# A change to a kernel

A Trainium2 kernel in raw Bass. Each change is traced through the code before it is run; then its result is given, and at the end why.

## The inputs

The reference program's inputs, by name, type and shape:

~~~text
x: float32 [4, 512, 128]
ctx_1024: float32 [4, 32, 128]
L0_xattn_Wq: float32 [128, 128]
L0_xattn_Wk: float32 [128, 128]
L0_xattn_Wv: float32 [128, 128]
L0_xattn_gru_wih: float32 [384, 128]
L0_xattn_gru_whh: float32 [384, 128]
L0_xattn_gru_bih: float32 [384]
L0_xattn_gru_bhh: float32 [384]
L0_xattn_slot_norm_w: float32 [128]
L0_xattn_input_norm_w: float32 [128]
L0_ffn_Wg: float32 [128, 8]
L0_ffn_W1: float32 [8, 128, 512]
L0_ffn_W2: float32 [8, 512, 128]
~~~

## The kernel

This version passes the check below. Parts that the changes do not touch are left out, as marked.

~~~python
import concourse.bass as bass
from concourse import mybir
from contextlib import ExitStack
def slot_attention_and_switch_ffn(
    nc: bass.Bass,
    x: bass.AP,
    ctx_in: bass.AP,
    Wq: bass.AP,
    Wk: bass.AP,
    Wv: bass.AP,
    wih: bass.AP,
    whh: bass.AP,
# ... lines 13 to 20 left out
):
# ... lines 22 to 27 left out
    P = 128
    B, N, D = x.shape
    M = ctx_in.shape[1]
    G3 = wih.shape[0]
    E = Wg.shape[1]
    H = W1.shape[2]
    CAP = N // E
    NG = 2
    BG = B // NG
    C = N // P
    CG = BG * C
# ... lines 39 to 46 stand in the diff
    EPS_LN = 1e-5
    SCALE = float(D) ** -0.5
    DROPPED = 1024.0
    ctx = ExitStack()
    with ctx:
        def sb(name, shape, dt=f32):
            return ctx.enter_context(nc.sbuf_tensor(name, shape, dt))
        def sem(name):
            return ctx.enter_context(nc.semaphore(name))
        def sems(name, n):
            return [sem(f"{name}{i}") for i in range(n)]
        x_tok = sb("x_tok", [P, B * C, D])
        xn_tok = sb("xn_tok", [P, B * C, D])
# ... lines 60 to 73 stand in the diff
        Wg_t = sb("Wg_t", [P, E])
        Wg_c = sb("Wg_c", [P, E])
        WkvT = sb("WkvT", [P, 2, D])
# ... lines 77 to 92 stand in the diff
        pair_iota = sb("pair_iota", [P, NP])
        rev = sb("rev", [P, CG, E])
        mhalf = sb("mhalf", [P, B * C])
        stats = sb("stats", [P, B * C, 6])
        mv = sb("mv", [P, B * C, 2])
# ... lines 98 to 122 stand in the diff
        lsum = sb("lsum", [P, B * C])
        gate = sb("gate", [P, B * C])
        first = sb("first", [P, B * C, E])
        fmax = sb("fmax", [P, B * C])
# ... lines 127 to 130 left out
        slot0 = sb("slot0", [P, B * C])
        slot = sb("slot", [P, B * C])
        slot_r = sb("slot_r", [P, B * C], f32r)
# ... lines 134 to 140 stand in the diff
        xln = x_tok
        srow = h2
        hid = [a[:, :, :].rearrange("p b n -> p (b n)").rearrange("p (e j s) -> p e j s", e=2, j=J)
               for a in (r_b, z_b)]
        xe = q_b[:, :, :].rearrange("p b n -> p (b n)").rearrange("p (e b c) -> p e b c", e=E, b=B)
        oT = d_b
        res = h
        bank = [ctx.enter_context(nc.psum_tensor(f"bank{i}", [P, N], f32)) for i in range(8)]
        RB, ZB, HB, XB = ([bank[4 * g + k] for g in range(NG)] for k in range(4))
        tok_bank = [bank[0], bank[1], bank[4], bank[5]]
        row_bank = [bank[2], bank[3], bank[6], bank[7]]
        logit_bank = [bank[2], bank[7]]
        pos_bank = [bank[3], bank[6]]
        hid_bank = [bank[2], bank[3]]
        y_bank = [bank[6], bank[7]]
        back_bank = [bank[2], bank[3], bank[6], bank[7]]
        x_in = sems("x_in", B)
        ctx_in_s, wkv_in, wq_in, wih_in, whh_in = (sem(n) for n in ("ctx_ld", "wkv_ld", "wq_ld", "wih_ld", "whh_ld"))
# ... lines 159 to 172 stand in the diff
        lgP, lgs, lmx, dl, lx, ls, gt, fi, fm, mk, posP, mp, pr, so, sl, slr = (
            sem(n) for n in ("lgP", "lgs", "lmx", "dl", "lx", "ls", "gt", "fi", "fm", "mk", "posP", "mp",
                             "pr", "so", "sl", "slr"))
        dsp, xeP, xeC, srP, srC, cmb, hidP, hidC, yP, yh, yl, accP, oTs, backP, fin = (
            sem(n) for n in ("dsp", "xeP", "xeC", "srP", "srC", "cmb", "hidP", "hidC", "yP", "yh", "yl",
                             "accP", "oTs", "backP", "fin"))
        block = ctx.enter_context(nc.Block())
        def batch(g, i):
            return BG * g + i
        @block.sync
        def _(sp):
# ... lines 184 to 188 left out
            for b in range(B):
                sp.wait_ge(fin, (b + 1) * C)
                sp.dma_start(out[b].rearrange("(c p) d -> p c d", p=P),
                             res[:, b, :].rearrange("p (c d) -> p c d", d=D)).then_inc(out_done[b], 16)
# ... lines 193 to 195 left out
        def _(pool):
            nc.gpsimd.memset(ident[:, :], 0.0).then_inc(pool_set, 1)
            nc.gpsimd.memset(tri[:, :], 1.0).then_inc(pool_set, 1)
            pool.wait_ge(pool_set, 2)
            nc.gpsimd.affine_select(out=ident[:, :], in_=ident[:, :], compare_op=ALU.not_equal, fill=1.0,
                                    base=0, pattern=[[-1, P]], channel_multiplier=1).then_inc(pool_set, 1)
            nc.gpsimd.affine_select(out=tri[:, :], in_=tri[:, :], compare_op=ALU.is_gt, fill=0.0,
                                    base=0, pattern=[[1, P]], channel_multiplier=-1).then_inc(pool_set, 1)
            nc.gpsimd.iota(slot_iota[:, :], [[1, N]], base=0, channel_multiplier=0,
                           allow_small_or_imprecise_dtypes=True).then_inc(pool_set, 1)
            nc.gpsimd.iota(pair_iota[:, :], [[P, NP]], base=0, channel_multiplier=1,
# ... lines 207 to 215 stand in the diff
            pool.wait_ge(crho, 1)
            nc.gpsimd.tensor_tensor(rho_c[:, :], rho_c[:, :], mhalf[:, 0:1], ALU.pow).then_inc(crho, 1)
            for b in range(B):
                cs = slice(b * C, (b + 1) * C)
                pool.wait_ge(xmv, (b + 1) * C)
                nc.gpsimd.tensor_scalar(rstd[:, cs], mv[:, cs, 1], 1.0, EPS_LN, ALU.mult, ALU.add).then_inc(xrstd, 1)
                pool.wait_ge(xrstd, 2 * b + 1)
                nc.gpsimd.tensor_tensor(rstd[:, cs], rstd[:, cs], mhalf[:, 0:C], ALU.pow).then_inc(xrstd, 1)
            def rho_step(g, t):
                s = S[g]
                pool.wait_ge(s["msT"], t + 1)
# ... lines 227 to 247 stand in the diff
                pool.wait_ge(x2mv, (b + 1) * C)
                nc.gpsimd.tensor_scalar(rstd[:, cs], mv[:, cs, 1], 1.0, EPS_LN, ALU.mult, ALU.add).then_inc(x2rs, 1)
                pool.wait_ge(x2rs, 2 * b + 1)
                nc.gpsimd.tensor_tensor(rstd[:, cs], rstd[:, cs], mhalf[:, 0:C], ALU.pow).then_inc(x2rs, 1)
                pool.wait_ge(xhi, b + 1)
                nc.gpsimd.tensor_tensor(x_lo[:, cs, :], xln[:, cs, :], x_hi[:, cs, :].bitcast(f32),
                                        ALU.subtract).then_inc(xlo, 1)
        @block.scalar
        def _(act):
            act.dma_start(ctx_t[:, :], ctx_in.rearrange("b m d -> (b m) d")).then_inc(ctx_in_s, 16)
            act.dma_start(rows[0:3, :], bih.rearrange("(a d) -> a d", d=D)).then_inc(rows_in, 16)
            act.dma_start(rows[3:6, :], bhh.rearrange("(a d) -> a d", d=D)).then_inc(rows_in, 16)
            act.dma_start(rows[6:7, :], slot_w.rearrange("(a d) -> a d", d=D)).then_inc(rows_in, 16)
            act.dma_start(rows[7:8, :], input_w.rearrange("(a d) -> a d", d=D)).then_inc(rows_in, 16)
            act.dma_start(Wk_t[:, :], Wk).then_inc(wkv_in, 16)
            act.dma_start(Wv_t[:, :], Wv).then_inc(wkv_in, 16)
            act.dma_start(Wq_t[:, :], Wq).then_inc(wq_in, 16)
            act.dma_start(whh_t[:, :, :], whh.rearrange("(a p) d -> p a d", p=P)).then_inc(whh_in, 16)
            act.dma_start(wih_t[:, :, :], wih.rearrange("(a p) d -> p a d", p=P)).then_inc(wih_in, 16)
            act.dma_start(Wg_t[:, :], Wg).then_inc(wg_in, 16)
            act.wait_ge(wtr, 2)
            nc.scalar.activation(WkvT[:, :, :], bank[0][:, 0:2 * P].rearrange("p (a d) -> p a d", d=D),
                                 ACT.Copy).then_inc(wtr_c, 1)
            act.wait_ge(wtr, 3)
            nc.scalar.activation(whhT[:, :], bank[2][:, 0:G3], ACT.Copy).then_inc(wtr_c, 1)
            act.wait_ge(wtr, 4)
            nc.scalar.activation(wihT[:, :], bank[1][:, 0:G3], ACT.Copy).then_inc(wtr_c, 1)
            def square(g, i, t):
                s, b = S[g], batch(g, i)
                act.wait_ge(s["h_ready"], BG * t + i + 1)
                nc.scalar.activation(h2[:, b, :], h[:, b, :], ACT.Square).then_inc(s["sq"], 1)
            for b in range(B):
                act.wait_ge(xnT, b + 1)
                nc.scalar.activation(h[:, b, :], bank[4 + b][:, :], ACT.Copy).then_inc(S[b // BG]["h_ready"], 1)
                square(b // BG, b % BG, 0)
            for b in range(B):
                act.wait_ge(xTp, b + 1)
                nc.scalar.activation(xT[:, b, :], bank[4 + b][:, :], ACT.Copy).then_inc(xTc, 1)
            def exps(g, t):
                s = S[g]
# ... lines 288 to 298 stand in the diff
                nc.scalar.activation(z_b[:, b, :], ZB[g][:, :], ACT.Tanh, bias=half_b[:, 1:2],
                                     scale=0.5).then_inc(s["tz"], 1)
            def candidate(g, i, t):
                s, b, k = S[g], batch(g, i), BG * t + i + 1
                act.wait_ge(s["q2"], k)
                nc.scalar.activation(n_b[:, b, :], q_b[:, b, :], ACT.Tanh, bias=cols[:, 2:3]).then_inc(s["n"], 1)
# ... lines 305 to 333 stand in the diff
                    cs = slice(b * C, (b + 1) * C)
                    act.wait_ge(x2P, b + 1)
                    nc.scalar.activation(x2_tok[:, cs, :], tok_bank[b][:, :].rearrange("p (c d) -> p c d", d=D),
                                         ACT.Copy).then_inc(x2c, 1)
                    act.wait_ge(x2ln, (b + 1) * C)
                    nc.scalar.activation(x_hi[:, cs, :], xln[:, cs, :], ACT.Copy).then_inc(xhi, 1)
# ... lines 340 to 342 left out
            for b in range(B):
                act.wait_ge(xeP, b + 1)
                nc.scalar.activation(xe[:, :, b, :], tok_bank[b][:, :].rearrange("p (e c) -> p e c", c=CAP),
                                     ACT.Copy).then_inc(xeC, 1)
                act.wait_ge(srP, b + 1)
                nc.scalar.activation(srow[:, b, :], row_bank[b][:, :], ACT.Copy).then_inc(srC, 1)
            def gelu(k):
                for e in range(2):
                    for half in range(2):
                        n = (2 * k + e) * 2 + half
                        act.wait_ge(hidP, n + 1)
                        dst = hid[k % 2][:, e, 2 * half:2 * half + 2, :]
                        if k >= 2:
                            act.wait_ge(yP, k - 1)
                        nc.scalar.activation(dst, hid_bank[half][:, :].rearrange("p (a s) -> p a s", s=B * CAP),
                                             ACT.Gelu_apprx_tanh).then_inc(hidC, 1)
            def y_high(k):
# ... lines 360 to 362 left out
                nc.scalar.activation(y_hi[:, k % 2, :, :], y_bank[k % 2][:, :].rearrange("p (b d) -> p b d", d=D),
                                     ACT.Copy).then_inc(yh, 1)
# ... lines 365 to 369 left out
            for b in range(B):
                act.wait_ge(accP, NP - 1 + b + 1)
                nc.scalar.activation(oT[:, b, :], tok_bank[b][:, :], ACT.Copy).then_inc(oTs, 1)
        @block.vector
        def _(dve):
            v = nc.vector
            v.memset(mean_w[:, :], 1.0 / D).then_inc(dve_set, 1)
# ... lines 377 to 389 stand in the diff
            def x_stats(b):
                dve.wait_ge(x_in[b], 16)
                for c in range(b * C, (b + 1) * C):
# ... lines 393 to 396 left out
            def x_norm(b):
                dve.wait_ge(xrstd, 2 * b + 2)
                for c in range(b * C, (b + 1) * C):
                    v.tensor_scalar(xn_tok[:, c, :], x_tok[:, c, :], mv[:, c, 0:1], rstd[:, c:c + 1],
                                    ALU.subtract, ALU.mult).then_inc(xnorm, 1)
            x_stats(0)
            dve.wait_ge(crho, 2)
            v.tensor_scalar(ctx_n[:, :], ctx_t[:, :], rho_c[:, 0:1], None, ALU.mult).then_inc(cnorm, 1)
# ... lines 405 to 407 left out
            v.tensor_copy(cols[:, :], bank[3][:, 0:8]).then_inc(m_c, 1)
            dve.wait_ge(m_c, 1)
            v.tensor_tensor(half_b[:, :], cols[:, 0:2], cols[:, 3:5], ALU.add).then_inc(m_c, 1)
            dve.wait_ge(wtr, 2)
            v.tensor_scalar(PnT[:, :], bank[3][:, 0:P], cols[:, 7:8], None, ALU.mult).then_inc(m_c, 1)
            dve.wait_ge(m_c, 3)
# ... lines 414 to 453 stand in the diff
                dve.wait_ge(s["denc"], t + 1)
# ... lines 455 to 464 stand in the diff
                v.scalar_tensor_tensor(out=q_b[:, b, :], in0=HB[g][:, :], scalar=cols[:, 5:6], in1=r_b[:, b, :],
                                       op0=ALU.add, op1=ALU.mult).then_inc(s["q"], 1)
                dve.wait_ge(s["q"], k)
                dve.wait_ge(s["xn"], k)
                v.tensor_tensor(q_b[:, b, :], q_b[:, b, :], XB[g][:, :], ALU.add).then_inc(s["q2"], 1)
# ... lines 470 to 510 stand in the diff
                dve.wait_ge(x2c, b + 1)
                for c in range(b * C, (b + 1) * C):
                    v.bn_stats(stats[:, c, :], x2_tok[:, c, :]).then_inc(x2st, 1)
# ... lines 514 to 516 left out
            def x2_norm(b):
                dve.wait_ge(x2rs, 2 * b + 2)
                for c in range(b * C, (b + 1) * C):
                    v.tensor_scalar(xln[:, c, :], x2_tok[:, c, :], mv[:, c, 0:1], rstd[:, c:c + 1],
                                    ALU.subtract, ALU.mult).then_inc(x2ln, 1)
            def route(g):
                gs = slice(g * CG, (g + 1) * CG)
                full = [P, CG, E]
                def wide(a):
                    return a[:, gs].unsqueeze(2).broadcast_to(full)
                dve.wait_ge(lgP, g + 1)
                dve.wait_ge(x2rs, 2 * BG * (g + 1))
                v.tensor_tensor(lg[:, gs, :], logit_bank[g][:, 0:CG * E].rearrange("p (c e) -> p c e", e=E),
                                wide(rstd), ALU.mult).then_inc(lgs, 1)
# ... lines 531 to 555 left out
                v.scalar_tensor_tensor(out=slot[:, gs], in0=slot0[:, gs], scalar=float(CAP * E), in1=over[:, gs],
                                       op0=ALU.add, op1=ALU.add).then_inc(sl, 1)
# ... lines 558 to 565 left out
            for g in range(NG):
                x2_stats(batch(g, 0))
                x2_norm(batch(g, 0))
                x2_stats(batch(g, 1))
                x2_norm(batch(g, 1))
                route(g)
                dispatch_hot(batch(g, 0))
                dispatch_hot(batch(g, 1))
            def combine_hot(k):
                if k >= 2:
# ... lines 576 to 582 stand in the diff
                if k >= 2:
                    dve.wait_ge(accP, k - 1)
                v.tensor_tensor(y_lo[:, k % 2, :, :], y_bank[k % 2][:, :].rearrange("p (b d) -> p b d", d=D),
                                y_hi[:, k % 2, :, :].bitcast(f32), ALU.subtract).then_inc(yl, 1)
# ... lines 587 to 589 left out
            for b in range(B):
                dve.wait_ge(backP, b + 1)
                for c in range(C):
                    n = b * C + c
                    v.scalar_tensor_tensor(out=res[:, b, c * D:(c + 1) * D], in0=back_bank[b][:, c * D:(c + 1) * D],
                                           scalar=gate[:, n:n + 1], in1=x2_tok[:, n, :],
                                           op0=ALU.mult, op1=ALU.add).then_inc(fin, 1)
        @block.tensor
        def _(pe):
            mm = nc.tensor.matmul
            tr = nc.tensor.transpose
            pe.wait_ge(pool_set, 4)
            pe.wait_ge(rows_in, 64)
            tr(bank[3][:, 0:8], rows[:, :], ident[0:8, 0:8]).then_inc(wtr, 1)
# ... lines 604 to 608 left out
            tr(bank[3][:, 0:P], ctx_n[:, :], ident[:, :]).then_inc(wtr, 1)
            pe.wait_ge(whh_in, 16)
            for a in range(3):
                last = tr(bank[2][:, a * P:(a + 1) * P], whh_t[:, a, :], ident[:, :])
            last.then_inc(wtr, 1)
            pe.wait_ge(wih_in, 16)
            for a in range(3):
                last = tr(bank[1][:, a * P:(a + 1) * P], wih_t[:, a, :], ident[:, :])
            last.then_inc(wtr, 1)
            def norm_T(b):
                pe.wait_ge(xnorm, (b + 1) * C)
                for c in range(C):
                    last = tr(bank[4 + b][:, c * P:(c + 1) * P], xn_tok[:, b * C + c, :], ident[:, :])
                last.then_inc(xnT, 1)
# ... lines 623 to 625 left out
            mm(bank[0][:, 0:B * M], WkvT[:, 0, :], PnT[:, :], start=True, stop=True)
            mm(bank[0][:, B * M:2 * B * M], WkvT[:, 1, :], PnT[:, :], start=True, stop=True).then_inc(kv_p, 1)
            norm_T(1)
# ... lines 629 to 665 stand in the diff
                if i > 0:
# ... lines 667 to 681 stand in the diff
                    last = tr(bank[4 + b][:, c * P:(c + 1) * P], x_tok[:, b * C + c, :], ident[:, :])
                last.then_inc(xTp, 1)
            def x2_back(b):
                g = b // BG
                pe.wait_ge(x2T, b + 1)
                for c in range(C):
                    last = tr(tok_bank[b][:, c * P:(c + 1) * P], xT[:, b, c * P:(c + 1) * P], ident[:, :])
                last.then_inc(x2P, 1)
                for c in range(C):
                    n = (b % BG) * C + c
                    last = mm(logit_bank[g][:, n * E:(n + 1) * E], xT[:, b, c * P:(c + 1) * P], Wg_c[:, :],
                              start=True, stop=True)
# ... lines 694 to 724 stand in the diff
                pe.wait_ge(mk, g + 1)
                m4 = mask[:, g * CG:(g + 1) * CG, :].rearrange("p (b c) e -> p b c e", c=C)
                o4 = pos_bank[g][:, 0:CG * E].rearrange("p (b c e) -> p b c e", c=C, e=E)
                for i in range(BG):
                    for k in range(1, C):
                        mm(o4[:, i, k:C, :].rearrange("p c e -> p (c e)"), ones_b[:, :],
                           m4[:, i, 0:C - k, :].rearrange("p c e -> p (c e)"), start=(i == 0 and k == 1),
                           stop=False, skip_group_check=True)
                last = mm(pos_bank[g][:, 0:CG * E], tri[:, :],
                          mask[:, g * CG:(g + 1) * CG, :].rearrange("p c e -> p (c e)"),
                          start=False, stop=True, skip_group_check=True)
                last.then_inc(posP, 1)
            def slot_rows(b):
                pe.wait_ge(slr, b // BG + 1)
                for c in range(C):
                    last = mm(row_bank[b][:, c * P:(c + 1) * P], slot_r[:, b * C + c:b * C + c + 1].broadcast_to([P, P]),
                              ident_r[:, :], start=True, stop=True)
                last.then_inc(srP, 1)
            def dispatch(b):
                pe.wait_ge(xlo, b + 1)
                pe.wait_ge(x2ln, (b + 1) * C)
                for c in range(C):
                    pe.wait_ge(dsp, b * C + c + 1)
                    for part in (x_hi, x_lo):
                        last = mm(tok_bank[b][:, :], part[:, b * C + c, :], disp[:, b % 2, c, :],
# ... lines 750 to 757 left out
            def up(k):
                for e in range(2):
                    ex_ = 2 * k + e
                    rhs = xe[:, ex_, :, :].rearrange("p b c -> p (b c)")
                    for half in range(2):
# ... lines 763 to 765 left out
                        for a in range(2):
                            j = 2 * half + a
                            last = mm(hid_bank[half][:, a * B * CAP:(a + 1) * B * CAP],
                                      W1_t[:, ex_, j * P:(j + 1) * P], rhs, start=True, stop=True)
                        last.then_inc(hidP, 1)
            def down(k):
# ... lines 772 to 774 left out
                for b in range(B):
                    for j in range(J):
                        for e in range(2):
                            last = mm(y_bank[k % 2][e * CAP:(e + 1) * CAP, b * D:(b + 1) * D],
                                      hid[k % 2][:, e, j, b * CAP:(b + 1) * CAP], W2_t[:, 2 * k + e, j, :],
                                      start=(j == 0), stop=(j == J - 1))
                last.then_inc(yP, 1)
            def combine(k):
                pe.wait_ge(yl, k + 1)
# ... lines 784 to 790 stand in the diff
            pe.wait_ge(w1_in, 16)
            pe.wait_ge(w2_in, 16)
            pe.wait_ge(xeC, B)
# ... lines 794 to 802 left out
            for b in range(B):
                pe.wait_ge(oTs, b + 1)
                for c in range(C):
                    last = tr(back_bank[b][:, c * P:(c + 1) * P], oT[:, b, c * P:(c + 1) * P], ident[:, :])
                last.then_inc(backP, 1)
# ... lines 808 to 826 left out
~~~

## The check

Each version is built for the chip and then run in the instruction-level simulator with its race detector on. The run must end, and the outputs must be finite and agree with the reference within bounds. A version can fail by a data race, a semaphore race, a deadlock, NaN or inf, wrong values, a read of memory that it has not written, or a refusal by the build. The simulator fills memory that was never written with NaN and refuses most reads of bytes that still belong to an earlier tile. The race detector takes semaphore waits and drains, with what follows from them, as order. Queue order serves between TensorE's matmuls and transposes, except in the row-tile case below; on another engine it does not order a compute instruction's write after an earlier compute instruction's read, whatever the distance. It also counts as data races, when nothing orders them, two engines on one PSUM bank and 32-partition quadrant, reads included; two matmuls from different row tiles of one tiling mode into one bank and quadrant; and two Pool instructions in which different Q7 cores both read or both write the same 16 partitions, the cores being counted from each operand's start partition. A wait on an engine's compute instruction covers its earlier compute instructions. Most reads of SBUF or PSUM bytes last written under another tensor's name are refused, padding included.

## Change 1, to the kernel above

~~~diff
--- before.py
+++ after.py
@@ -39,8 +39,10 @@
     J = H // P
     NP = E // 2
     KG = BG * M
+    NH = N // 2
+    HS = [(hf, i) for hf in range(2) for i in range(BG)]
     SQ = 32
-    NB = N // SQ
+    NB = NH // SQ
     ITERS = 3
     EPS_RMS = 1e-6
     EPS_ATT = 1e-6
@@ -60,14 +62,7 @@
         xT = sb("xT", [P, B, N])
         h = sb("h", [P, B, N])
         h2 = sb("h2", [P, B, N])
-        ctx_t = sb("ctx_t", [P, D])
-        ctx_n = sb("ctx_n", [P, D])
-        ctx_sq = sb("ctx_sq", [P, D])
         Wq_t = sb("Wq_t", [P, D])
-        Wk_t = sb("Wk_t", [P, D])
-        Wv_t = sb("Wv_t", [P, D])
-        wih_t = sb("wih_t", [P, 3, D])
-        whh_t = sb("whh_t", [P, 3, D])
         rows = sb("rows", [8, D])
         cols = sb("cols", [P, 8])
         half_b = sb("half_b", [P, 2])
@@ -77,16 +72,18 @@
         wihT = sb("wihT", [P, G3])
         whhT = sb("whhT", [P, G3])
         PnT = sb("PnT", [P, B * M])
-        kvT = sb("kvT", [P, 2, B * M])
+        kT = sb("kT", [P, B * M])
         Msc = sb("Msc", [P, B * M])
-        VW = [sb(f"VW{g}", [KG, G3]) for g in range(NG)]
+        VW = [sb(f"VW{b}", [P, G3], f32r) for b in range(B)]
         W1_t = sb("W1_t", [P, E, H])
         W2_t = sb("W2_t", [P, E, J, D])
         ident = sb("ident", [P, P])
         ident_r = sb("ident_r", [P, P], f32r)
         center = sb("center", [P, P])
         mean_w = sb("mean_w", [P, M])
-        block1 = sb("block1", [KG, KG])
+        block1 = sb("block1", [P, P])
+        fold = sb("fold", [P, P])
+        pick = sb("pick", [P, 2, 4, 4, M], f32r)
         tri = sb("tri", [P, P], bf16)
         ones_b = sb("ones_b", [P, P], bf16)
         slot_iota = sb("slot_iota", [P, N])
@@ -98,25 +95,34 @@
         rstd = sb("rstd", [P, B * C])
         ssq = sb("ssq", [P, 1])
         rho_c = sb("rho_c", [P, 1])
-        mse = [sb(f"mse{g}", [KG, NB]) for g in range(NG)]
-        rho = [sb(f"rho{g}", [KG, NB]) for g in range(NG)]
-        rhoT = [sb(f"rhoT{g}", [KG, N]) for g in range(NG)]
-        sc = [sb(f"sc{g}", [KG, N]) for g in range(NG)]
-        smax = [sb(f"smax{g}", [KG, 1]) for g in range(NG)]
-        nmax = [sb(f"nmax{g}", [KG, 1]) for g in range(NG)]
-        esum = [sb(f"esum{g}", [KG, 1]) for g in range(NG)]
-        einv = [sb(f"einv{g}", [KG, 1]) for g in range(NG)]
+        mse = [sb(f"mse{g}", [P, NB]) for g in range(NG)]
+        rho = [sb(f"rho{g}", [P, NB]) for g in range(NG)]
+        rhoT = [sb(f"rhoT{g}", [P, NH]) for g in range(NG)]
+        sc = [sb(f"sc{g}", [P, NH]) for g in range(NG)]
+        smax = [sb(f"smax{g}", [P, 1]) for g in range(NG)]
+        nmax = [sb(f"nmax{g}", [P, 1]) for g in range(NG)]
+        omax = [sb(f"omax{g}", [KG, 1]) for g in range(NG)]
+        esum = [sb(f"esum{g}", [P, 1]) for g in range(NG)]
+        einv = [sb(f"einv{g}", [P, 1]) for g in range(NG)]
         ex = sc
-        dlhs = [sb(f"dlhs{g}", [KG, KG]) for g in range(NG)]
-        denc = [sb(f"denc{g}", [KG, NB]) for g in range(NG)]
-        deni = [sb(f"deni{g}", [KG, NB]) for g in range(NG)]
-        attn = [sb(f"attn{g}", [KG, N]) for g in range(NG)]
+        dlhs = [sb(f"dlhs{g}", [P, P]) for g in range(NG)]
+        denc = [sb(f"denc{g}", [P, NB]) for g in range(NG)]
+        deni = [sb(f"deni{g}", [P, NB]) for g in range(NG)]
+        attn = [sb(f"attn{g}", [P, NH]) for g in range(NG)]
+        at_hi = [sb(f"at_hi{g}", [P, NH], f32r) for g in range(NG)]
+        at_lo = [sb(f"at_lo{g}", [P, NH], f32r) for g in range(NG)]
         msT = attn
+        at4 = sb("at4", [P, B, N], f32r)
         r_b = sb("r_b", [P, B, N])
         z_b = sb("z_b", [P, B, N])
         q_b = sb("q_b", [P, B, N])
         n_b = sb("n_b", [P, B, N])
         d_b = sb("d_b", [P, B, N])
+        wih_t = n_b[:, 0, 0:G3].rearrange("p (a d) -> p a d", d=D)
+        whh_t = n_b[:, 1, 0:G3].rearrange("p (a d) -> p a d", d=D)
+        Wk_t, Wv_t = n_b[:, 2, 0:D], n_b[:, 2, D:2 * D]
+        ctx_t, ctx_n, ctx_sq = (n_b[:, 3, k * D:(k + 1) * D] for k in range(3))
+        v4 = q_b[:, :, 0:P]
         lg = sb("lg", [P, B * C, E])
         lmax = sb("lmax", [P, B * C])
         lex = sb("lex", [P, B * C, E])
@@ -134,7 +140,7 @@
         x_hi = sb("x_hi", [P, B * C, D], f32r)
         x_lo = sb("x_lo", [P, B * C, D], f32r)
         disp = sb("disp", [P, 2, C, N], f32r)
-        comb = sb("comb", [P, 2, B, N], f32r)
+        comb = [at4, sb("comb", [P, B, N], f32r)]
         y_hi = sb("y_hi", [P, 2, B, D], f32r)
         y_lo = sb("y_lo", [P, 2, B, D], f32r)
         x2_tok = xn_tok
@@ -159,14 +165,14 @@
         rows_in, wg_in = sem("rows_ld"), sem("wg_ld")
         w1_in, w2_in = sem("w1_ld"), sem("w2_ld")
         out_done = sems("out_done", B)
-        pool_set, dve_set = sem("pool_set"), sem("dve_set")
+        pool_set, dve_set, fold_set, pick_set = (sem(n) for n in ("pool_set", "dve_set", "fold_set", "pick_set"))
         xstat, xmv, xrstd, xnorm, xnT, hinit, xTp, xTc = (
             sem(n) for n in ("xstat", "xmv", "xrstd", "xnorm", "xnT", "hinit", "xTp", "xTc"))
         cssq, crho, cnorm, wtr, wtr_c, kv_p, kv_c, m_p, m_c, vw_p, vw_c = (
             sem(n) for n in ("cssq", "crho", "cnorm", "wtr", "wtr_c", "kv_p", "kv_c", "m_p", "m_c", "vw_p", "vw_c"))
         names = ["h_ready", "sq", "ms", "msT", "mse", "rho", "rhoT", "smax", "nmax", "exp", "einv",
-                 "dlhs", "den", "denT", "denc", "deni", "rdT", "attn",
-                 "rh", "xn", "zp", "tr", "r", "q", "q2", "tz", "n", "d", "e"]
+                 "dlhs", "den", "denT", "denc", "deni", "rdT", "attn", "omax", "fmx", "fold", "ahi", "alo",
+                 "st", "at4", "rh", "xn", "zp", "tr", "r", "q", "q2", "tz", "z", "zh", "n", "c"]
         S = [{k: sem(f"{k}_{'AB'[g]}") for k in names} for g in range(NG)]
         x2T, x2P, x2st, x2mv, x2rs, x2ln, x2c, xhi, xlo = (
             sem(n) for n in ("x2T", "x2P", "x2st", "x2mv", "x2rs", "x2ln", "x2c", "xhi", "xlo"))
@@ -207,9 +213,13 @@
                            allow_small_or_imprecise_dtypes=True).then_inc(pool_set, 1)
             nc.gpsimd.iota(rev[:, :, :], [[0, CG], [-1, E]], base=E, channel_multiplier=0,
                            allow_small_or_imprecise_dtypes=True).then_inc(pool_set, 1)
-            def rsqrt(dst, src, eps, wait_sem, wait_val, mid, done, done_val, mh):
-                pool.wait_ge(wait_sem, wait_val)
-                nc.gpsimd.tensor_scalar(dst, src, eps, None, ALU.add).then_inc(mid, 1)
+            pool.wait_ge(pool_set, 4)
+            for k in range(2):
+                nc.gpsimd.tensor_copy(fold[:, k * KG:(k + 1) * KG], ident[:, 0:KG]).then_inc(fold_set, 1)
+            pool.wait_ge(fold_set, 2)
+            for k in range(2):
+                nc.gpsimd.tensor_tensor(fold[:, k * KG:(k + 1) * KG], fold[:, k * KG:(k + 1) * KG],
+                                        ident[:, KG:P], ALU.add).then_inc(fold_set, 1)
             pool.wait_ge(dve_set, 5)
             pool.wait_ge(cssq, 1)
             nc.gpsimd.tensor_scalar(rho_c[:, :], ssq[:, :], 1.0 / D, EPS_RMS, ALU.mult, ALU.add).then_inc(crho, 1)
@@ -227,21 +237,21 @@
                 nc.gpsimd.tensor_scalar(mse[g][:, :], msT[g][:, :].rearrange("p (j q) -> p j q", q=SQ)[:, :, 0],
                                         1.0, EPS_RMS, ALU.mult, ALU.add).then_inc(s["mse"], 1)
                 pool.wait_ge(s["mse"], t + 1)
-                nc.gpsimd.tensor_tensor(rho[g][:, :], mse[g][:, :], mhalf[0:KG, 0:NB], ALU.pow).then_inc(s["rho"], 1)
+                nc.gpsimd.tensor_tensor(rho[g][:, :], mse[g][:, :], mhalf[:, 0:NB], ALU.pow).then_inc(s["rho"], 1)
             def gru_step(g, i, t):
                 s, b, k = S[g], batch(g, i), BG * t + i + 1
-                pool.wait_ge(s["tr"], k)
-                nc.gpsimd.tensor_scalar(r_b[:, b, :], r_b[:, b, :], 0.5, 0.5, ALU.mult, ALU.add).then_inc(s["r"], 1)
-                pool.wait_ge(s["n"], k)
-                nc.gpsimd.tensor_tensor(d_b[:, b, :], h[:, b, :], n_b[:, b, :], ALU.subtract).then_inc(s["d"], 1)
+                pool.wait_ge(s["tz"], k)
+                nc.gpsimd.tensor_scalar(d_b[:, b, :], z_b[:, b, :], 0.5, 0.5, ALU.mult, ALU.add).then_inc(s["z"], 1)
+                pool.wait_ge(s["z"], k)
+                nc.gpsimd.tensor_tensor(d_b[:, b, :], d_b[:, b, :], h[:, b, :], ALU.mult).then_inc(s["zh"], 1)
             rho_step(0, 0)
             for t in range(ITERS):
+                rho_step(1, t)
                 gru_step(0, 0, t)
-                rho_step(1, t)
                 gru_step(0, 1, t)
-                gru_step(1, 0, t)
                 if t + 1 < ITERS:
                     rho_step(0, t + 1)
+                gru_step(1, 0, t)
                 gru_step(1, 1, t)
             for b in range(B):
                 cs = slice(b * C, (b + 1) * C)
@@ -288,11 +298,17 @@
                 act.wait_ge(s["nmax"], t + 1)
                 nc.scalar.activation(ex[g][:, :], sc[g][:, :], ACT.Exp, bias=nmax[g][:, 0:1],
                                      accum_out=esum[g][:, 0:1]).then_inc(s["exp"], 1)
+            def spread(g, i, t):
+                s, k = S[g], BG * t + i + 1
+                act.wait_ge(s["st"], k)
+                nc.scalar.activation(at4[:, batch(g, i), :], XB[g][:, :], ACT.Copy).then_inc(s["at4"], 1)
             def reset(g, i, t):
                 s, b, k = S[g], batch(g, i), BG * t + i + 1
                 act.wait_ge(s["rh"], k)
                 nc.scalar.activation(r_b[:, b, :], RB[g][:, :], ACT.Tanh, bias=half_b[:, 0:1],
                                      scale=0.5).then_inc(s["tr"], 1)
+                act.wait_ge(s["tr"], k)
+                nc.scalar.activation(r_b[:, b, :], r_b[:, b, :], ACT.Copy, bias=0.5, scale=0.5).then_inc(s["r"], 1)
             def update(g, i, t):
                 s, b, k = S[g], batch(g, i), BG * t + i + 1
                 act.wait_ge(s["zp"], k)
@@ -305,29 +321,23 @@
             act.wait_ge(m_c, 4)
             exps(0, 0)
             for t in range(ITERS):
-                reset(0, 0, t)
-                update(0, 0, t)
-                candidate(0, 0, t)
-                if t + 1 < ITERS:
-                    square(0, 0, t + 1)
-                reset(0, 1, t)
-                exps(1, t)
-                update(0, 1, t)
-                candidate(0, 1, t)
-                if t + 1 < ITERS:
-                    square(0, 1, t + 1)
-                reset(1, 0, t)
-                update(1, 0, t)
-                candidate(1, 0, t)
-                if t + 1 < ITERS:
-                    square(1, 0, t + 1)
-                reset(1, 1, t)
-                if t + 1 < ITERS:
-                    exps(0, t + 1)
-                update(1, 1, t)
-                candidate(1, 1, t)
-                if t + 1 < ITERS:
-                    square(1, 1, t + 1)
+                for g in range(NG):
+                    spread(g, 0, t)
+                    spread(g, 1, t)
+                    reset(g, 0, t)
+                    update(g, 0, t)
+                    candidate(g, 0, t)
+                    if g == 0:
+                        exps(1, t)
+                    elif t + 1 < ITERS:
+                        exps(0, t + 1)
+                    if t + 1 < ITERS:
+                        square(g, 0, t + 1)
+                    reset(g, 1, t)
+                    update(g, 1, t)
+                    candidate(g, 1, t)
+                    if t + 1 < ITERS:
+                        square(g, 1, t + 1)
             for g in range(NG):
                 for i in range(BG):
                     b = batch(g, i)
@@ -377,13 +387,19 @@
             v.memset(ones_b[:, :], 1.0).then_inc(dve_set, 1)
             v.memset(block1[:, :], 0.0).then_inc(dve_set, 1)
             dve.wait_ge(dve_set, 3)
-            for i in range(BG):
+            for i in range(P // M):
                 last = v.memset(block1[i * M:(i + 1) * M, i * M:(i + 1) * M], 1.0)
             last.then_inc(dve_set, 1)
             v.memset(mhalf[:, :], -0.5).then_inc(dve_set, 1)
             dve.wait_ge(pool_set, 4)
             v.tensor_scalar(center[:, :], ident[:, :], -1.0 / D, None, ALU.add).then_inc(dve_set, 1)
             v.tensor_copy(ident_r[:, :], ident[:, :]).then_inc(dve_set, 1)
+            v.memset(pick[:, :, :, :, :].bitcast(f32), 0.0).then_inc(pick_set, 1)
+            dve.wait_ge(pick_set, 1)
+            for part in range(2):
+                for rep in range(2):
+                    v.tensor_copy(pick[:, part, :, 2 * rep + part, :],
+                                  ident[:, :].rearrange("p (a m) -> p a m", m=M)).then_inc(pick_set, 1)
             dve.wait_ge(ctx_in_s, 16)
             v.tensor_tensor_reduce(out=ctx_sq[:, :], in0=ctx_t[:, :], in1=ctx_t[:, :], scale=1.0, scalar=0.0,
                                    op0=ALU.mult, op1=ALU.add, accum_out=ssq[:, 0:1]).then_inc(cssq, 1)
@@ -414,40 +430,53 @@
             v.tensor_scalar(half_b[:, :], half_b[:, :], 0.5, None, ALU.mult).then_inc(m_c, 1)
             x_norm(1)
             dve.wait_ge(kv_p, 1)
-            v.tensor_copy(kvT[:, :, :], bank[0][:, 0:2 * B * M].rearrange("p (a m) -> p a m", a=2)).then_inc(kv_c, 1)
+            v.tensor_copy(kT[:, :], bank[0][:, 0:B * M]).then_inc(kv_c, 1)
+            v.tensor_copy(v4[:, :, :].rearrange("p b (s m) -> p b s m", m=M),
+                          bank[0][:, B * M:2 * B * M].rearrange("p (b m) -> p b m", m=M).unsqueeze(2)
+                          .broadcast_to([P, B, P // M, M])).then_inc(kv_c, 1)
             x_stats(2)
             dve.wait_ge(m_p, 1)
             v.tensor_scalar(Msc[:, :], bank[3][:, 0:B * M], cols[:, 6:7], SCALE, ALU.mult, ALU.mult).then_inc(m_c, 1)
             v.tensor_copy(Wg_c[:, :], bank[3][:, 256:256 + E]).then_inc(m_c, 1)
             x_stats(3)
             x_norm(2)
-            for g in range(NG):
-                dve.wait_ge(vw_p, g + 1)
-                v.tensor_copy(VW[g][:, :], bank[1 + g][0:KG, 0:G3]).then_inc(vw_c, 1)
+            for b in range(B):
+                dve.wait_ge(vw_p, b + 1)
+                bk = bank[(1, 2)[b % 2]]
+                v.tensor_copy(VW[b][:, :], bk[:, 0:G3]).then_inc(vw_c, 1)
+                dve.wait_ge(vw_c, 2 * b + 1)
+                v.tensor_tensor(VW[b][2 * M:P, :], bk[2 * M:P, 0:G3], VW[b][2 * M:P, :].bitcast(f32),
+                                ALU.subtract).then_inc(vw_c, 1)
             x_norm(3)
+            def squares(g, t):
+                dve.wait_ge(S[g]["ms"], t + 1)
+                v.transpose(msT[g][:, :], HB[g][:, 0:NH]).then_inc(S[g]["msT"], 1)
             def scores(g, t):
                 s = S[g]
-                dve.wait_ge(s["ms"], t + 1)
-                v.transpose(msT[g][:, :], HB[g][0:KG, :]).then_inc(s["msT"], 1)
                 dve.wait_ge(s["rho"], t + 1)
                 v.transpose(rhoT[g][:, :].rearrange("p (j q) -> p j q", q=SQ),
-                            rho[g][:, :].unsqueeze(2).broadcast_to([KG, NB, SQ])).then_inc(s["rhoT"], 1)
+                            rho[g][:, :].unsqueeze(2).broadcast_to([P, NB, SQ])).then_inc(s["rhoT"], 1)
                 dve.wait_ge(s["rhoT"], t + 1)
-                v.tensor_tensor_reduce(out=sc[g][:, :], in0=RB[g][0:KG, :], in1=rhoT[g][:, :], scale=1.0,
+                v.tensor_tensor_reduce(out=sc[g][:, :], in0=RB[g][:, 0:NH], in1=rhoT[g][:, :], scale=1.0,
                                        scalar=-3.0e38, op0=ALU.mult, op1=ALU.max,
                                        accum_out=smax[g][:, 0:1]).then_inc(s["smax"], 1)
                 dve.wait_ge(s["smax"], t + 1)
-                v.tensor_scalar(nmax[g][:, :], smax[g][:, :], -1.0, None, ALU.mult).then_inc(s["nmax"], 1)
+                v.tensor_scalar(omax[g][:, :], smax[g][KG:P, :], -1.0, None, ALU.mult).then_inc(s["omax"], 1)
+                dve.wait_ge(s["omax"], t + 1)
+                v.scalar_tensor_tensor(out=nmax[g][0:KG, :], in0=smax[g][0:KG, :], scalar=-1.0, in1=omax[g][:, :],
+                                       op0=ALU.mult, op1=ALU.min).then_inc(s["fmx"], 1)
+                dve.wait_ge(s["fmx"], t + 1)
+                v.tensor_copy(nmax[g][KG:P, :], nmax[g][0:KG, :]).then_inc(s["nmax"], 1)
             def softmax_scale(g, t):
                 s = S[g]
-                dve.wait_ge(s["exp"], t + 1)
-                v.reciprocal(einv[g][:, :], esum[g][:, :]).then_inc(s["einv"], 1)
+                dve.wait_ge(s["fold"], t + 1)
+                v.reciprocal(einv[g][:, :], XB[g][:, 0:1]).then_inc(s["einv"], 1)
                 dve.wait_ge(s["einv"], t + 1)
                 v.tensor_scalar(dlhs[g][:, :], block1[:, :], einv[g][:, 0:1], None, ALU.mult).then_inc(s["dlhs"], 1)
             def attention(g, t):
                 s = S[g]
                 dve.wait_ge(s["den"], t + 1)
-                v.transpose(msT[g][:, :], XB[g][0:KG, :]).then_inc(s["denT"], 1)
+                v.transpose(msT[g][:, :], XB[g][:, 0:NH]).then_inc(s["denT"], 1)
                 dve.wait_ge(s["denT"], t + 1)
                 v.tensor_scalar(denc[g][:, :], msT[g][:, :].rearrange("p (j q) -> p j q", q=SQ)[:, :, 0],
                                 EPS_ATT, None, ALU.add).then_inc(s["denc"], 1)
@@ -455,10 +484,15 @@
                 v.reciprocal(deni[g][:, :], denc[g][:, :]).then_inc(s["deni"], 1)
                 dve.wait_ge(s["deni"], t + 1)
                 v.transpose(rhoT[g][:, :].rearrange("p (j q) -> p j q", q=SQ),
-                            deni[g][:, :].unsqueeze(2).broadcast_to([KG, NB, SQ])).then_inc(s["rdT"], 1)
+                            deni[g][:, :].unsqueeze(2).broadcast_to([P, NB, SQ])).then_inc(s["rdT"], 1)
                 dve.wait_ge(s["rdT"], t + 1)
                 v.scalar_tensor_tensor(out=attn[g][:, :], in0=ex[g][:, :], scalar=einv[g][:, 0:1],
                                        in1=rhoT[g][:, :], op0=ALU.mult, op1=ALU.mult).then_inc(s["attn"], 1)
+                dve.wait_ge(s["attn"], t + 1)
+                v.tensor_copy(at_hi[g][:, :], attn[g][:, :]).then_inc(s["ahi"], 1)
+                dve.wait_ge(s["ahi"], t + 1)
+                v.tensor_tensor(at_lo[g][:, :], attn[g][:, :], at_hi[g][:, :].bitcast(f32),
+                                ALU.subtract).then_inc(s["alo"], 1)
             def gru_in(g, i, t):
                 s, b, k = S[g], batch(g, i), BG * t + i + 1
                 dve.wait_ge(s["r"], k)
@@ -470,41 +504,40 @@
             def gru_out(g, i, t):
                 s, b, k = S[g], batch(g, i), BG * t + i + 1
                 dve.wait_ge(s["tz"], k)
-                dve.wait_ge(s["d"], k)
-                v.scalar_tensor_tensor(out=d_b[:, b, :], in0=z_b[:, b, :], scalar=1.0, in1=d_b[:, b, :],
-                                       op0=ALU.add, op1=ALU.mult).then_inc(s["e"], 1)
-                dve.wait_ge(s["e"], k)
-                v.scalar_tensor_tensor(out=h[:, b, :], in0=d_b[:, b, :], scalar=0.5, in1=n_b[:, b, :],
+                dve.wait_ge(s["n"], k)
+                v.scalar_tensor_tensor(out=n_b[:, b, :], in0=z_b[:, b, :], scalar=-1.0, in1=n_b[:, b, :],
+                                       op0=ALU.add, op1=ALU.mult).then_inc(s["c"], 1)
+                dve.wait_ge(s["c"], k)
+                dve.wait_ge(s["zh"], k)
+                v.scalar_tensor_tensor(out=h[:, b, :], in0=n_b[:, b, :], scalar=-0.5, in1=d_b[:, b, :],
                                        op0=ALU.mult, op1=ALU.add).then_inc(s["h_ready"], 1)
             def final_x(g, i):
                 b = batch(g, i)
                 dve.wait_ge(xTc, b + 1)
                 dve.wait_ge(S[g]["h_ready"], BG * ITERS + i + 1)
                 v.tensor_tensor(xT[:, b, :], xT[:, b, :], h[:, b, :], ALU.add).then_inc(x2T, 1)
+            squares(0, 0)
             scores(0, 0)
             softmax_scale(0, 0)
             attention(0, 0)
             for t in range(ITERS):
-                gru_in(0, 0, t)
-                gru_out(0, 0, t)
-                scores(1, t)
-                gru_in(0, 1, t)
-                softmax_scale(1, t)
-                gru_out(0, 1, t)
-                attention(1, t)
-                if t + 1 == ITERS:
-                    final_x(0, 0)
-                    final_x(0, 1)
-                gru_in(1, 0, t)
-                gru_out(1, 0, t)
-                if t + 1 < ITERS:
-                    scores(0, t + 1)
-                gru_in(1, 1, t)
-                if t + 1 < ITERS:
-                    softmax_scale(0, t + 1)
-                gru_out(1, 1, t)
-                if t + 1 < ITERS:
-                    attention(0, t + 1)
+                for g in range(NG):
+                    og, ot = (1, t) if g == 0 else (0, t + 1)
+                    if ot < ITERS:
+                        squares(og, ot)
+                    else:
+                        final_x(0, 0)
+                        final_x(0, 1)
+                    gru_in(g, 0, t)
+                    if ot < ITERS:
+                        scores(og, ot)
+                    gru_out(g, 0, t)
+                    gru_in(g, 1, t)
+                    if ot < ITERS:
+                        softmax_scale(og, ot)
+                    gru_out(g, 1, t)
+                    if ot < ITERS:
+                        attention(og, ot)
             final_x(1, 0)
             final_x(1, 1)
             def x2_stats(b):
@@ -576,7 +609,7 @@
                     dve.wait_ge(accP, k - 1)
                 for b in range(B):
                     dve.wait_ge(srC, b + 1)
-                    v.tensor_scalar(comb[:, k % 2, b, :], srow[:, b, :], pair_iota[:, k:k + 1], None,
+                    v.tensor_scalar(comb[k % 2][:, b, :], srow[:, b, :], pair_iota[:, k:k + 1], None,
                                     ALU.is_equal).then_inc(cmb, 1)
             def y_low(k):
                 dve.wait_ge(yh, k + 1)
@@ -629,37 +662,62 @@
             pe.wait_ge(wq_in, 16)
             pe.wait_ge(wg_in, 16)
             pe.wait_ge(dve_set, 7)
-            pe.wait_ge(kv_c, 1)
-            mm(bank[3][:, 0:B * M], Wq_t[:, :], kvT[:, 0, :], start=True, stop=True)
+            pe.wait_ge(kv_c, 2)
+            mm(bank[3][:, 0:B * M], Wq_t[:, :], kT[:, :], start=True, stop=True)
             mm(bank[3][:, 256:256 + E], center[:, :], Wg_t[:, :], start=True, stop=True).then_inc(m_p, 1)
             pe.wait_ge(wtr_c, 3)
-            for g in range(NG):
-                mm(bank[1 + g][0:KG, 0:G3], kvT[:, 1, g * KG:(g + 1) * KG], wihT[:, :],
+            for b in range(B):
+                if b >= 2:
+                    pe.wait_ge(vw_c, 2 * (b - 1))
+                mm(bank[(1, 2)[b % 2]][:, 0:G3], v4[:, b, :], wihT[:, :],
                    start=True, stop=True).then_inc(vw_p, 1)
             norm_T(2)
             norm_T(3)
             def scores(g, t):
                 s = S[g]
                 pe.wait_ge(s["h_ready"], BG * (t + 1))
-                for i in range(BG):
-                    b = batch(g, i)
-                    mm(RB[g][i * M:(i + 1) * M, :], Msc[:, b * M:(b + 1) * M], h[:, b, :], start=True, stop=True)
+                for hf, i in HS:
+                    b, p = batch(g, i), hf * KG + i * M
+                    mm(RB[g][p:p + M, 0:NH], Msc[:, b * M:(b + 1) * M], h[:, b, hf * NH:(hf + 1) * NH],
+                       start=True, stop=True)
                 pe.wait_ge(s["sq"], BG * (t + 1))
-                for i in range(BG):
-                    b = batch(g, i)
-                    last = mm(HB[g][i * M:(i + 1) * M, :], mean_w[:, :], h2[:, b, :], start=True, stop=True)
+                for hf, i in HS:
+                    b, p = batch(g, i), hf * KG + i * M
+                    last = mm(HB[g][p:p + M, 0:NH], mean_w[:, :], h2[:, b, hf * NH:(hf + 1) * NH],
+                              start=True, stop=True)
                 last.then_inc(s["ms"], 1)
+            def exp_sums(g, t):
+                s = S[g]
+                pe.wait_ge(s["exp"], t + 1)
+                mm(XB[g][:, 0:1], fold[:, :], esum[g][:, 0:1], start=True, stop=True).then_inc(s["fold"], 1)
             def denominators(g, t):
                 s = S[g]
                 pe.wait_ge(s["dlhs"], t + 1)
-                mm(XB[g][0:KG, :], dlhs[g][:, :], ex[g][:, :], start=True, stop=True).then_inc(s["den"], 1)
+                mm(XB[g][:, 0:NH], dlhs[g][:, :], ex[g][:, :], start=True, stop=True).then_inc(s["den"], 1)
+            def four_sets(g, i, t):
+                s = S[g]
+                if i == 0:
+                    pe.wait_ge(s["alo"], t + 1)
+                else:
+                    pe.wait_ge(s["at4"], BG * t + i)
+                for hf in range(2):
+                    for part, a in enumerate((at_hi[g], at_lo[g])):
+                        last = mm(XB[g][:, hf * NH:(hf + 1) * NH],
+                                  pick[:, part, hf * BG + i, :, :].rearrange("p s m -> p (s m)"), a[:, :],
+                                  start=(part == 0), stop=(part == 1))
+                last.then_inc(s["st"], 1)
             def from_slots(g, i, t):
+                from_slots_r(g, i, t)
+                from_slots_nz(g, i, t)
+            def from_slots_r(g, i, t):
                 s, b = S[g], batch(g, i)
                 if i == 0:
                     pe.wait_ge(s["smax"], t + 1)
                 else:
                     pe.wait_ge(s["tr"], BG * t + i)
                 mm(RB[g][:, :], whhT[:, 0:P], h[:, b, :], start=True, stop=False)
+            def from_slots_nz(g, i, t):
+                s, b = S[g], batch(g, i)
                 if i > 0:
                     pe.wait_ge(s["q"], BG * t + i)
                 mm(HB[g][:, :], whhT[:, 2 * P:3 * P], h[:, b, :], start=True, stop=True)
@@ -667,15 +725,16 @@
                     pe.wait_ge(s["tz"], BG * t + i)
                 mm(ZB[g][:, :], whhT[:, P:2 * P], h[:, b, :], start=True, stop=False)
             def from_attention(g, i, t):
-                s = S[g]
-                pe.wait_ge(s["attn"], t + 1)
-                w = VW[g][i * M:(i + 1) * M, :]
-                a = attn[g][i * M:(i + 1) * M, :]
+                s, b = S[g], batch(g, i)
+                pe.wait_ge(s["at4"], BG * t + i + 1)
+                w, a = VW[b], at4[:, b, :]
                 mm(RB[g][:, :], w[:, 0:P], a, start=False, stop=True).then_inc(s["rh"], 1)
-                if i > 0:
+                mm(ZB[g][:, :], w[:, P:2 * P], a, start=False, stop=True).then_inc(s["zp"], 1)
+                if i == 0:
+                    pe.wait_ge(s["at4"], BG * (t + 1))
+                else:
                     pe.wait_ge(s["q2"], BG * t + i)
                 mm(XB[g][:, :], w[:, 2 * P:3 * P], a, start=True, stop=True).then_inc(s["xn"], 1)
-                mm(ZB[g][:, :], w[:, P:2 * P], a, start=False, stop=True).then_inc(s["zp"], 1)
             def x_T(b):
                 pe.wait_ge(S[b // BG]["h_ready"], b % BG + 1)
                 for c in range(C):
@@ -694,31 +753,36 @@
                 if b % BG == BG - 1:
                     last.then_inc(lgP, 1)
             pe.wait_ge(m_c, 6)
-            pe.wait_ge(vw_c, 2)
+            pe.wait_ge(vw_c, 2 * B)
+            pe.wait_ge(fold_set, 4)
+            pe.wait_ge(pick_set, 5)
             scores(0, 0)
             for b in range(B):
                 x_T(b)
+            exp_sums(0, 0)
+            from_slots_r(0, 0, 0)
             denominators(0, 0)
+            from_slots_nz(0, 0, 0)
             for t in range(ITERS):
-                from_slots(0, 0, t)
-                from_attention(0, 0, t)
-                if t == 0:
-                    pe.wait_ge(xTc, B)
-                scores(1, t)
-                from_slots(0, 1, t)
-                from_attention(0, 1, t)
-                denominators(1, t)
-                from_slots(1, 0, t)
-                from_attention(1, 0, t)
-                if t + 1 < ITERS:
-                    scores(0, t + 1)
-                else:
-                    x2_back(0)
-                    x2_back(1)
-                from_slots(1, 1, t)
-                from_attention(1, 1, t)
-                if t + 1 < ITERS:
-                    denominators(0, t + 1)
+                for g in range(NG):
+                    og, ot = (1, t) if g == 0 else (0, t + 1)
+                    four_sets(g, 0, t)
+                    if g == 0 and t == 0:
+                        pe.wait_ge(xTc, B)
+                    if ot < ITERS:
+                        scores(og, ot)
+                    four_sets(g, 1, t)
+                    from_attention(g, 0, t)
+                    if ot == ITERS:
+                        x2_back(0)
+                        x2_back(1)
+                    from_slots(g, 1, t)
+                    from_attention(g, 1, t)
+                    if ot < ITERS:
+                        exp_sums(og, ot)
+                        from_slots_r(og, 0, ot)
+                        denominators(og, ot)
+                        from_slots_nz(og, 0, ot)
             x2_back(2)
             x2_back(3)
             def positions(g):
@@ -784,7 +848,7 @@
                 pe.wait_ge(cmb, (k + 1) * B)
                 for b in range(B):
                     for part in (y_hi, y_lo):
-                        last = mm(tok_bank[b][:, :], part[:, k % 2, b, :], comb[:, k % 2, b, :],
+                        last = mm(tok_bank[b][:, :], part[:, k % 2, b, :], comb[k % 2][:, b, :],
                                   start=(k == 0 and part is y_hi), stop=(k == NP - 1 and part is y_lo))
                     if k == NP - 1 or b == B - 1:
                         last.then_inc(accP, 1)
~~~

### Trace

1. The hunks in order.
- Constants: NH = 256, HS, NB = 8.
- SBUF: ctx, Wk, Wv, wih and whh become views of n_b; v4 is a view of q_b; VW becomes four f32r tensors; fold, pick, omax, at_hi, at_lo and at4 are new; comb[0] is at4.
- Semaphores: fold_set, pick_set and more group names.
- Pool: fold is built; gru_step now computes z*h.
- ScalarE: spread is added, reset gains an affine, and the loop order changes.
- VectorE: block1, pick, kT, v4, the VW high/low split, squares, the max fold, at_hi/at_lo, gru_out and the order.
- TensorE: VW, scores, exp_sums, four_sets, from_attention and the order.

2. Space and counts. Shapes read as B=4, M=32, N=512, D=128. Bytes per partition removed: 5632 loads, 512 kvT, 6144 from rhoT/sc/attn, 256 from the small ones, 8192 comb. Added: 3072 VW, 256 block1, 512 fold, 4096 pick, 512 dlhs, 4096 at_hi/at_lo, 8192 at4, 8 omax. The net is +8 bytes before padding. The full total needs left-out lines, so it cannot be formed; growth is negligible. Group names go from 29 to 37, doubled to 74, with about 80 others.

3. Does an n_b view get overwritten early? whh_t (batch 1) and wih_t (batch 0) are read by transposes that raise wtr to 3 and 4; ScalarE waits both before any candidate. Wk/Wv and ctx are consumed before kv_p and PnT, which precede q2, on which candidate waits. All views share the name n_b. v4 is read by the four VW matmuls; VectorE waits vw_p 4 before gru_in writes q_b. Closed.

4. Setup sets. fold: two copies after pool_set 4, wait fold_set 2, two adds, total 4. fold[q,c] is 1 for q%64 == c%64, and every Pool operand starts at partition 0. block1 is four 32×32 blocks; dve_set stays at 7. pick: memset gives 1, the wait, then four copies give 5. TensorE waits 4 and 5. The memset writes through `.bitcast(f32)` into an f32r tensor; whether the builder objects is not shown, and zero is exact either way.

5. VW banks. b=0 bank1, b=1 bank2, b=2 bank1 after vw_c 2, b=3 bank2 after vw_c 4. VectorE raises 2 per batch and waits 2b+1 before the in-place subtract. No cycle: x_norm(3), after this loop, is needed only by norm_T(3), also after it. Rows 0..63 hold the high part and 64..127 the low part, since v4 repeats v four times.

6. Scores. HS puts outputs at partitions 0, 32, 64, 96, each 32 wide, in RB and HB columns 0:256. Those are the legal start partitions in the Trainium skill's TensorE page, and each matmul clears only its own quadrant in the bank. squares and mse read [128,256] and [128,8]. Max fold: omax = -smax[64:128]; nmax[0:64] = min(-smax, omax); then it is copied up. Both SBUF inputs of that op start in quadrant 0. Each step waits on the one before.

7. Sums. fold gives esum[j]+esum[64+j] on both halves in XB column 0. The einv read precedes dlhs, on which denominators waits before overwriting XB. denT is read before alo, on which four_sets(g,0) waits. from_slots_r waits smax, so VectorE has left RB; nz follows denominators, so HB is free. No two engines share these banks with nothing to order them.

8. four_sets values. For high, s = 0 and 2; for low, s = 1 and 3. Out row s*32+m is high, low, high, low; VW rows are high, high, low, low. The K=128 product therefore sums all four partial products of batch i. hf=1's start clears the bank's bits, but hf=0's columns are complete by then, so data stay. at4 holds already rounded values.

9. XB handover, group 0, t=0. four_sets(0,0) waits alo 1; spread waits st 1 and raises at4 to 1; four_sets(0,1) waits at4 1; spread raises it to 2. from_attention(0,0) uses RB and ZB after 1, then waits 2 before writing XB. The i=1 call waits q2 1. At t=2 the same values are 5 and 6. Rewriting at4 waits st, raised on TensorE after the previous readers. comb k=0 is written after srC, which lies behind all of them.

10. GRU reuse. d_b = 0.5*tz+0.5, then times h; n_b = (tz-1)*n; h = -0.5*n_b + d_b, which equals (1-z)n + zh. The h write waits zh, and n implies xn, so TensorE has finished reading h. The old square is behind sq. z_b, r_b, n_b and d_b are rewritten only behind the next scores, hence behind h_ready. r_b's affine is in place after a wait on tr, and gru_in waits r. Closed.

11. Does msT = attn race when squares(g,t+1) writes it on VectorE after at_lo reads attn? Queue order does not serve, but ms is raised by TensorE after it waited alo for t in four_sets. That orders it. The same path covers sc, einv, smax and omax.

12. Deadlock, g=0, t=1. TensorE: four_sets(0,0), scores(1,1) (h_ready and sq of group 1 came before spread(0,0)), four_sets(0,1), attention 0. VectorE: squares(1), gru_in(0,0), scores(1), gru_out. Pool: rho_step(1) then gru_step(0,0), which matches. ScalarE: exps(1) after candidate(0,0); nmax is already due, then square. reset(0,1) needs from_attention(0,1), which needs tr, q, tz and q2 of batch 0, all present. exp_sums(1) then releases softmax_scale, which precedes gru_out(0,1); denominators follows. g=1 mirrors it with Pool's rho_step(0,t+1) first. At t=2 final_x(0,*) precedes gru_in(1,0), and x2_back(0), (1) use banks 0, 1, 2, free by h_ready. At t=0, scores(1,0) waits xTc 4, freeing banks 4 to 7.

13. Weighing. No race, cycle or wrong index came out. The riskiest new access is XB's sharing among exp_sums, denominators, four_sets and xn; `pe.wait_ge(s["at4"], BG * (t + 1))` closes its last part. What remains is builder behaviour on the f32r tensor zeroed through a bitcast, and the unseen space total. The forecast is a pass.

Verdict before the run: it passes the check (chance of passing: 79 in 100).

### Result

The version passed the check.

## Why change 1 passed

A near version failed with a data race:

~~~text
RaceCondition: Single-core race (core 0)
READ(ident) without proper synchronization with prior op WRITE(ident) which is Pool instruction #8, but this READ is only synchronized with Pool instructions through #6.
Prior Instruction I-75 :  PL TensorScalarAffineSelect out=[dt.float32@ident_set:[[128, 128], [1, 128]]] in=[R[Pool_val_1065353216_76], dt.float32@ident_set:[[128, 128], [1, 128]]] base=0 pattern=[[-1, 128]] channel_multiplier=1 compare_op=AluOpType.not_equal fill_value=nan  update:S[pool_set]++1
Current Instruction I-82 :  PL TensorCopy out=[dt.float32@fold_set:[[128, 128], [1, 64]]] in=[dt.float32@ident_set:[[128, 128], [1, 64]]]  update:S[fold_set]++1
~~~

From that version to this one:

~~~diff
--- before.py
+++ after.py
@@ -214,4 +214,5 @@
             nc.gpsimd.iota(rev[:, :, :], [[0, CG], [-1, E]], base=E, channel_multiplier=0,
                            allow_small_or_imprecise_dtypes=True).then_inc(pool_set, 1)
+            pool.wait_ge(pool_set, 4)
             for k in range(2):
                 nc.gpsimd.tensor_copy(fold[:, k * KG:(k + 1) * KG], ident[:, 0:KG]).then_inc(fold_set, 1)
~~~

The easiest place to break is the new Pool block that builds `fold`. `ident` becomes final only in its `affine_select`, the third increment of `pool_set`; the `tri` one is the fourth. The earlier `pool.wait_ge(pool_set, 2)` covers only the two memsets. `pool.wait_ge(pool_set, 4)` orders the affine write before the copies from `ident[:, 0:KG]` and also before the adds from `ident[:, KG:P]`.

Without that line the near version raced: I-82, the Pool copy into `fold`, read `ident` written by I-75, Pool instruction #8, while Pool was synchronized only through #6. The message sets the deciding rule: a Pool read of an earlier Pool write needs a wait or an explicit drain, queue order being insufficient. The three iotas between them did not help. In the kernel before the change the printed readers of the finished `ident` were on other engines, behind `pe.wait_ge(pool_set, 4)` and `dve.wait_ge(pool_set, 4)`.

The Trainium skill's GPSIMD page warns about partitions that a different core wrote. Here both operands start at partition 0, so each core reads its own 16. The page does not say whether that case is safe, so harm on a chip is unclear; not run.

The trace in hindsight. The forecast was right. Step 4 decided the tested point: "two copies after pool_set 4" names the line that matters, but the step only counts it and never says that the read of `ident` on the same engine needs it. Step 13 ranked the XB handover as riskiest. Recounted: +8 bytes net before padding, names from 29 to 37, `fold_set` 4, `pick_set` 5, `at4` values 5 and 6 at t=2. The pass settles for the build and simulator the doubt over the memset through `.bitcast(f32)` and the space total, which rested on left-out lines.

To carry over. When a change adds a Pool instruction that reads a tensor built earlier on Pool, find the increment of its last write and check that Pool itself waits for that value, even if other engines already do.
